# A change to a kernel

A Trainium2 kernel in raw Bass for eight cores. Each change is traced through the code before it is run; then its result is given, and at the end why.

## The inputs

From the reference program:

~~~python
kernel_name = 'mk_adj_resnorm_d2_adj_256_c4acf1'
~~~

The reference program's inputs, by name, type and shape, before any split over the cores:

~~~text
x: float32 [128, 128, 256]
adj: float32 [128, 128, 128]
L0_gnn_w_se: float32 [3, 256]
L0_gnn_b_se: float32 [3]
L0_gnn_conv1_w: float32 [256, 256, 1]
L0_gnn_bn1_g: float32 [256]
L0_gnn_bn1_b: float32 [256]
L0_gnn_bn1_m: float32 [256]
L0_gnn_bn1_v: float32 [256]
L0_gnn_conv2_w: float32 [256, 256, 17]
L0_gnn_bn2_g: float32 [256]
L0_gnn_bn2_b: float32 [256]
L0_gnn_bn2_m: float32 [256]
L0_gnn_bn2_v: float32 [256]
L0_gnn_w_msg: float32 [256, 256]
L0_gnn_b_msg: float32 [256]
L0_gnn_w_ih: float32 [768, 512]
L0_gnn_b_ih: float32 [768]
L0_gnn_w_hh: float32 [768, 256]
L0_gnn_b_hh: float32 [768]
L1_gnn_weight: float32 [256, 256]
L1_gnn_bias: float32 [256]
~~~

## The kernel

This version passes the check below. Parts that the changes do not touch are left out, as marked.

~~~python
# ... lines 1 to 3 stand in the diff
F32 = mybir.dt.float32
F32R = mybir.dt.float32r
ALU = mybir.AluOpType
ACT = mybir.ActivationFunctionType
CORES = 8
BATCH = 128
P = 128
KT = 2
D = KT * P
GB = 4
COLS = GB * P
BATCHES = BATCH // CORES
GROUPS = BATCHES // GB
PAIRS = BATCHES // 2
# ... lines 18 to 20 left out
OUTS = 16
NODE_WINDOWS = P // OUTS
WINDOW = OUTS + TAPS - 1
FREQS = WINDOW // 2
FREQ_ROWS = 2 * FREQS
ROWS = P
WINDOWS = NODE_WINDOWS * FREQ_ROWS // ROWS
OPACK = P // TAPS
OGROUPS = -(-D // OPACK)
OPAD = OGROUPS * OPACK + 1
OSTEP = -(-OGROUPS // PAIRS)
TAP_BANKS = 3
OFIRST = 2
Y_BUFFERS = 3
WEIGHTS_FREE, ROWS_FREE, FIRST_FREE = 6, 8, 12
SE = 3
SE_ROWS = 2 * 32 + SE
# ... lines 38 to 43 left out
W_OUT = D + SE_COLS
WARM_UP = 10
def wait(engine, semaphore, count):
    if not isinstance(count, int) or count > 0:
        engine.wait_ge(semaphore, count)
def rounded_parts(engine, chain, high, low, value):
    sem, n = chain
    engine.tensor_copy(high, value).then_inc(sem, 1)
    engine.wait_ge(sem, n + 1)
    engine.tensor_tensor(low, value, high.bitcast(F32), ALU.subtract).then_inc(sem, 1)
    return sem, n + 2
class Memory:
    START = 16512
    FREQ_BYTES = 2 * OPAD * 4
    BLOCK = FREQS * FREQ_BYTES
# ... lines 59 to 64 stand in the diff
        self.nc = nc
        self.free = [list(span) for span in free]
    def __call__(self, name, shape, dt=F32):
        size = 4
        for n in shape[1:]:
            size *= n
        for span in self.free:
            if span[0] + size <= span[1]:
                offset = span[0]
                span[0] += -(-size // 32) * 32
                return self.nc.alloc_sbuf_tensor_at(name, shape, dt, offset=offset)
        raise ValueError(f"no room for {name}: {size} of {self.free}")
def layer_tensors(nc):
# ... lines 78 to 93 left out
    for front, plan in zip(fronts, plans):
        end = front
        for free, tensors in plan.items():
            memory = Memory(nc, [(end, front + free * Memory.FREQ_BYTES)])
# ... lines 98 to 100 left out
        rest.append((end, front + Memory.BLOCK))
    t["s_nodes"] = Memory(nc, [(Memory.KEPT, Memory.END)])("s_nodes", [P, BATCHES, SE_COLS])
    vectors = Memory(nc, [(Memory.VECTORS, Memory.KEPT)])
    for name, shape in (("ident", [P, P]), ("se_mask", [P, SE_HALF]), ("bmsg", [P, D]), ("bl1", [P, D]), ("bn2", [P, 4, KT]),
                        ("bg_raw", [P, 8, KT]), ("bg", [P, 4, KT])):
        t[name] = vectors(name, shape)
    work = Memory(nc, [(Memory.WORK, Memory.VECTORS)])
    for name, shape in (("w_msg_raw", [P, KT, D]), ("w_hh_raw", [P, KT, 3 * D]), ("w_ih_raw", [P, 2 * KT, 3 * D]),
                        ("inv_raw", [ROWS, WINDOWS, P]), ("mean_matrix", [P, P])):
        t[name] = work(name, shape)
    t["w_1_raw"] = t["w_msg_raw"]
# ... lines 112 to 147 stand in the diff
        s_w_in = sem("conv1_loaded")
        s_se_in = sem("se_bias_loaded")
        s_dft = sem("row_dft_loaded")
        s_tdft = sem("tap_dft_loaded")
# ... lines 152 to 162 left out
        s_hh = sem("h_high")
        s_hl = sem("h_low")
        s_f = sem("spectrum_done")
        s_s = sem("spectrum_copied")
# ... lines 167 to 181 stand in the diff
                cols = slice((q % 2) * 2 * P, (q % 2 + 1) * 2 * P)
                sp.dma_start(x[q % 2][:], xT[q // 2][:, :, cols].rearrange("k p c -> p k c")).then_inc(s_x[q % 2], 16)
            def load_taps(q, first=0):
                if q >= 2:
                    sp.wait_ge(s_tm, groups(q - 2)[-1] + 1)
                sp.dma_start(taps_in[q % 2][:, first:len(groups(q))], taps[:, groups(q)[first]:groups(q)[-1] + 1]).then_inc(s_taps[q % 2], 16)
            sp.dma_start(tdft[:], tap_dft).then_inc(s_tdft, 16)
            sp.dma_start(taps_in[0][:, 0:OFIRST], taps[:, 0:OFIRST]).then_inc(s_taps_first, 16)
            sp.dma_start(bn[:, 0:4], bn1).then_inc(s_bn_in, 16)
            sp.dma_start(ident[:], identity).then_inc(s_ident, 16)
            sp.dma_start(w_raw[:, :, 0:D], conv1_wT).then_inc(s_w_in, 16)
            sp.wait_ge(s_pool, 5)
            sp.dma_start(w_raw[:, :, D:D + SE], w_seT.rearrange("(k p) m -> p k m", p=P)[:, :, 0:SE]).then_inc(s_w_in, 16)
            for row in (0, 32):
                sp.dma_start(se_raw[row:row + 1, 0:SE], se_bias[0:SE].rearrange("s o -> o s")).then_inc(s_se_in, 16)
            load_taps(0, OFIRST)
            load_x(0)
            sp.dma_start(dft_raw[:], row_dft).then_inc(s_dft, 16)
            load_x(1)
            load_taps(1)
# ... lines 202 to 209 stand in the diff
            pool.memset(w_raw[:, :, D:W_OUT], 0.0).then_inc(s_pool, 1)
            pool.memset(se_raw[:], 0.0).then_inc(s_pool, 1)
            pool.wait_ge(s_pool, 5)
            pool.wait_ge(s_bn_in, 16)
            for n, (to, of, other, op) in enumerate(((3, 3, 4, ALU.add), (3, 3, 5, ALU.pow), (0, 0, 3, ALU.mult),
                                                     (2, 2, 0, ALU.mult), (1, 1, 2, ALU.subtract))):
                pool.tensor_tensor(bn[:, to], bn[:, of], bn[:, other], op).then_inc(s_bn, 1)
                pool.wait_ge(s_bn, n + 1)
# ... lines 218 to 225 stand in the diff
                    act.wait_ge(s_c, 2 * (q - 1))
                act.activation(xp[q % 2][0][:], x[q % 2][:], ACT.Copy).then_inc(s_xh, 1)
            def taps_high(of):
                for g in of:
                    act.wait_ge(s_tm, g + 1)
                    act.activation(weights_of(0, g), transformed(g), ACT.Copy).then_inc(s_th, 1)
            def h_high(q):
                for b in range(2 * q, 2 * q + 2):
                    act.wait_ge(s_c, b + 1)
                    if q >= 2:
                        act.wait_ge(s_f, KT * (q - 1))
                    act.activation(hp[q % 2][0][:, b % 2, :], c_banks[b % 3][:, 0:D], ACT.Relu).then_inc(s_hh, 1)
            taps_high(groups(0)[:OFIRST])
            x_high(0)
            taps_high(groups(0)[OFIRST:])
            x_high(1)
            h_high(0)
            for q in range(PAIRS):
                if q + 2 < PAIRS:
                    x_high(q + 2)
# ... lines 246 to 257 stand in the diff
                    dve.tensor_tensor(weights_of(1, g), transformed(g), weights_of(0, g).bitcast(F32), ALU.subtract).then_inc(s_tl, 1)
            dve.wait_ge(s_pool, 3)
            dve.memset(ones[:].bitcast(F32), 0.0).then_inc(s_w, 1)
            dve.wait_ge(s_w, 1)
            for row in (0, 32):
                dve.tensor_copy(ones[row:row + 1, :], all_ones[row:row + 1, :]).then_inc(s_w, 1)
            dve.wait_ge(s_ident, 16)
            dve.wait_ge(s_bn, 5)
            for n in range(2):
                for k in range(KT):
                    at = n * D + k * P
                    dve.tensor_scalar(diag[:, at:at + P], ident[:], bn[:, n, k:k + 1], None, ALU.mult).then_inc(s_diag, 1)
            taps_low(groups(0)[:OFIRST])
            dve.wait_ge(s_bc, 1)
            dve.tensor_copy(bias[:, 0:D], b_bank[:, D:2 * D]).then_inc(s_w, 1)
            dve.wait_ge(s_se_in, 32)
            dve.tensor_copy(bias[:, D:W_OUT], se_raw[:]).then_inc(s_w, 1)
            dve.wait_ge(s_w, 5)
            dve.tensor_tensor(bias[32:64, 0:D], b_bank[32:64, D:2 * D], bias[32:64, 0:D].bitcast(F32), ALU.subtract).then_inc(s_w, 1)
            dve.tensor_tensor(bias[32:64, D:W_OUT], se_raw[32:64, :], bias[32:64, D:W_OUT].bitcast(F32), ALU.subtract).then_inc(s_w, 1)
            dve.wait_ge(s_w_in, 32)
            for k in range(KT):
                dve.tensor_tensor(w_raw[:, k, 0:D], w_raw[:, k, 0:D], b_bank[:, 0:D], ALU.mult).then_inc(s_w, 1)
            dve.wait_ge(s_w, 7 + KT)
            chain = rounded_parts(dve, (s_w, 7 + KT), w[0][:], w[1][:], w_raw[:])
            assert chain[1] == CONV1_SPLIT
            dve.wait_ge(s_dft, 16)
            chain = rounded_parts(dve, chain, dft[0][:], dft[1][:], dft_raw[:])
            assert chain[1] == SETUP
            def h_low(q):
                for b in range(2 * q, 2 * q + 2):
                    dve.wait_ge(s_hh, b + 1)
                    dve.tensor_copy(s_nodes[:, b, :], c_banks[b % 3][:, D:W_OUT])
                    dve.scalar_tensor_tensor(hp[q % 2][1][:, b % 2, :], c_banks[b % 3][:, 0:D], 0.0,
                                             hp[q % 2][0][:, b % 2, :].bitcast(F32), ALU.max, ALU.subtract).then_inc(s_hl, 1)
            taps_low(groups(0)[OFIRST:])
            h_low(0)
# ... lines 295 to 302 stand in the diff
                for b in range(2):
                    wait(pe, s_hl, 2 * q + b - 2)
                    to = c_banks[(2 * q + b) % 3][:, 0:W_OUT]
                    n = 0
                    for l, r in ((0, 0), (0, 1), (1, 0)):
                        for k in range(KT):
                            nc.tensor.matmul(to, xp[i][l][:, k, b * P:(b + 1) * P], w[r][:, k, :], start=n == 0, stop=False)
                            n += 1
                    nc.tensor.matmul(to, ones[:], bias[:], start=False, stop=True).then_inc(s_c, 1)
            def taps_of(q, of):
                for g in of:
                    wait(pe, s_tl, g - TAP_BANKS + 1)
                    for k in range(KT):
                        rows = slice(k * FREQ_ROWS, (k + 1) * FREQ_ROWS)
                        mm = nc.tensor.matmul(transformed(g)[:, rows], taps_in[q % 2][:, g - groups(q)[0], k * P:(k + 1) * P],
                                              tdft[:], start=True, stop=True)
                    mm.then_inc(s_tm, 1)
            def dft_of(q):
                i = q % 2
                pe.wait_ge(s_hl, 2 * (q + 1))
                if q == 0:
                    pe.wait_ge(s_w, SETUP)
                for k in range(KT):
                    if q >= 1:
                        pe.wait_ge(s_s, KT * (q - 1) + k + 1)
# ... lines 328 to 331 left out
                    mm.then_inc(s_f, 1)
# ... lines 333 to 346 left out
            for q in range(PAIRS):
                if q + 1 < PAIRS:
                    conv1(q + 1)
# ... lines 350 to 357 stand in the diff
            return memory("gl_" + name, shape, dt)
        def sem(name):
            return ctx.enter_context(nc.semaphore("gl_" + name))
        def bank(name):
# ... lines 362 to 368 stand in the diff
        s_high, s_low, s_square = (work_space(f"s_{name}", [P, BATCHES, SE]) for name in ("high", "low", "square"))
        norm, norm_high, norm_low = (work_space(f"s_norm{part}", [P, BATCHES]) for part in ("", "_high", "_low"))
        w_msg, w_ih, w_hh, w_1, inv, msgp = ([ready[f"{name}_{part}"] for part in ("high", "low")]
                                             for name in ("w_msg", "w_ih", "w_hh", "w_1", "inv", "msg"))
        ident, bmsg, bl1, bn_raw, bg_raw, bg = (ready[name] for name in ("ident", "bmsg", "bl1", "bn2", "bg_raw", "bg"))
        s_nodes, se_mask, turned, spread = (ready[name] for name in ("s_nodes", "se_mask", "se_turned", "se_spread"))
        x = [ready[f"x_{i}"] for i in range(2)]
        xp = [[ready[f"x{i}_{part}"] for part in ("high", "low")] for i in range(2)]
        e, a, adj, a_parts = (ready[name] for name in ("e", "a", "adj", "a_parts"))
        ap = [a_parts[:, part] for part in range(2)]
        minus_half = sb("minus_half", [P, GB])
        eps = sb("eps", [P, GB])
        carrier = sb("wait_carrier", [P, 1])
        yf = [sb(f"spectra_in_{j}", [ROWS, 2 * WINDOWS, D]) for j in range(2)]
        yfp = pair("yf", [ROWS, 2 * WINDOWS, D])
        xc = sb("xc", [P, KT, COLS])
        xcp = [pair(f"xc{i}", [P, KT, COLS]) for i in range(2)]
        adj_o = sb("adj_o", [P, COLS])
        adjp = pair("adj", [P, COLS])
        nmpp = [pair(f"nmp{i}", [P, KT, COLS]) for i in range(2)]
# ... lines 389 to 391 left out
        hn = sb("hn", [P, COLS])
        u = sb("u", [P, KT, COLS])
        stats = sb("stats", [P, 3, GB, 6])
        moments = sb("moments", [P, 3, GB, 2])
        rstd = sb("rstd", [P, 3, GB])
        shift = sb("shift", [P, 2, GB])
        x2 = sb("x2", [P, GB, D])
        x2b = sb("x2b", [P, GB, D])
        up = pair("u", [P, KT, COLS])
        supp = pair("sup", [P, GB, D])
        y = sb("y", [P, GB, D])
# ... lines 403 to 408 stand in the diff
        mean_bank = work[4]
        nmp = [e, a]
        msg_sum = [e, a]
        def msg_banks(m):
            return (gate_banks[0], gate_banks[2]) if m == 1 else (work[0], work[1])
        def conv_banks(m):
            return (work[0], work[1]) if m else (work[3], work[4])
        def bank_r(g, k):
            return work[1] if (g, k) == (0, 1) else gate_banks[k]
        def bank_z(g, k):
            return work[0] if (g, k) == (0, 0) else gate_banks[2 * k]
# ... lines 420 to 442 left out
        def yf_parts(m, j):
            place = yfp if j == 0 else nmpp[m % 2 if m else 1]
            return [t[:] if j == 0 else t[:].rearrange("p k (b d) -> p (k b) d", d=D) for t in place]
        def nmp_sums(k, h):
# ... lines 447 to 452 stand in the diff
        s_mm = sem("products_done")
        s_b = sem("b_copied")
        s_y = sem("products_summed")
# ... lines 456 to 458 left out
        s_mean_matrix = sem("mean_matrix_set")
# ... lines 460 to 470 left out
        s_yf = [sem(f"spectra_loaded_{j}") for j in range(2)]
        s_adj = sem("adj_loaded")
        s_adjo = sem("adj_o_loaded")
        S = {}
# ... lines 475 to 483 left out
        block = ctx.enter_context(nc.Block())
# ... lines 485 to 493 left out
        def raw(piece):
            name, part = pieces[piece]
            return ready[name + "_raw"][:, part]
# ... lines 497 to 505 stand in the diff
        @block.sync
        def _(sp):
            def load_x(m):
                wait(sp, S["u_done"], KT * (m - 1))
                sp.dma_start(x[m % 2][:], xT[m].rearrange("k p c -> p k c")).then_inc(s_x[m % 2], 16)
            def load_adj(m):
                wait(sp, S["a"], m)
# ... lines 513 to 520 stand in the diff
            to = products_f.rearrange("b w f r o -> (b w) f r o")
            for f in range(FREQS):
                if f == ROWS_FREE:
                    sp.wait_ge(s_mm, ROWS_FREE)
                    load_x(0)
                if f == FIRST_FREE:
                    sp.wait_ge(s_mm, FIRST_FREE)
                    load_adj(0)
                    load_x(1)
                sp.wait_ge(s_y, 2 * (f + 1))
                sp.dma_start(to[:, f], yf_out[f % Y_BUFFERS][:]).then_inc(stored[f % Y_BUFFERS], 16)
                if f < len(pieces):
                    name, part = pieces[f]
                    src = sources[name].rearrange("(k p) m -> p k m", p=P)[:, part]
                    if f == W_1:
                        sp.wait_ge(s_wl, split_after[W_MSG] + 1)
                    sp.dma_start(raw(f), src).then_inc(s_load[f], 16)
            for i in range(Y_BUFFERS):
                sp.wait_ge(stored[i], 16 * len(range(i, FREQS, Y_BUFFERS)))
# ... lines 540 to 542 left out
            def step(g, i, now, ahead, behind, last):
# ... lines 544 to 549 left out
                if behind:
                    wait(sp, S["adj_low"], g - 1)
                    sp.dma_start(adj_o[:], adjT[g - 1]).then_inc(s_adjo, 16)
                if last:
                    for batches in result_parts(g - 2):
                        cut = slice(batches.start, batches.stop)
                        if g - 2 == GROUPS - 2:
                            sp.wait_ge(S["res_beside"], GB)
                        else:
                            sp.wait_ge(S["res"], GB * min(g - 2, GROUPS - 2) + batches.stop)
                        sp.dma_start(out[bass.ts(g - 2, GB)][cut].rearrange("b n d -> n b d"), res_of(g - 2)[:, cut]).then_inc(s_out, 16)
            steps(step)
            sp.wait_ge(s_out, 16 * (GROUPS + 1))
        @block.gpsimd
        def _(pool):
            def spread_lines(m):
                half, cut = (m * GB) // SE_HALF, slice((m * GB) % SE_HALF, (m * GB) % SE_HALF + GB)
                pool.wait_ge(s_turned_in, 1)
                wait(pool, S["pe_dist"], m)
# ... lines 569 to 577 stand in the diff
                    pool.memset(bg_raw[:, 6, :], -0.5).then_inc(s_chain, 1)
                if f == 5:
                    pool.wait_ge(s_chain, 2)
                    pool.tensor_tensor(bn_raw[:, 3], bn_raw[:, 3], bg_raw[:, 6], ALU.pow).then_inc(s_chain, 1)
# ... lines 582 to 586 left out
                if f == 7:
                    pool.wait_ge(s_chain, 5)
                    pool.tensor_tensor(bn_raw[:, 1], bn_raw[:, 1], bn_raw[:, 2], ALU.subtract).then_inc(s_chain, 1)
# ... lines 590 to 600 left out
            pool.wait_ge(s_mm, FREQS)
# ... lines 602 to 605 left out
            def step(g, i, now, ahead, behind, last):
                def adj_low():
                    pool.wait_ge(S["adj_high"], g)
                    high, low = adj_parts(g - 1)
                    pool.tensor_tensor(low, adj_o[:], high.bitcast(F32), ALU.subtract).then_inc(S["adj_low"], 1)
                def biased_rows():
                    if now:
                        wait(pool, S["y"], 2 * (g - 1))
# ... lines 614 to 641 left out
                if behind and now:
                    adj_low()
            steps(step)
# ... lines 645 to 653 stand in the diff
                act.activation(xp[m % 2][0][:], x[m % 2][:], ACT.Copy).then_inc(S["x_high"], 1)
            def messages_high(m):
                for h in range(2):
                    act.wait_ge(S["msg_sum"], KT * m + h + 1)
                    wait(act, S["pe_nmp"], KT * m)
                    act.activation(msgp[0][:, h, :], msg_sum[h][:], ACT.Relu).then_inc(S["msg_high"], 1)
            def exponentials(m):
                act.wait_ge(S["pe_dist"], m + 1)
                act.wait_ge(S["msg_low"], KT * (m + 1))
                act.activation(e[:], work[2][:], ACT.Exp).then_inc(S["e"], 1)
            def neighbours_high(m):
                for k in range(KT):
                    act.wait_ge(S["pe_nmp"], KT * m + k + 1)
                    for h in range(2):
                        act.activation(nmp_of(k, h), nmp_sums(k, h)[:, 1], ACT.Copy).then_inc(S["nmp_part"], 1)
                for k in range(KT):
                    act.wait_ge(S["nmp_sum"], GB * m + 2 * (k + 1))
                    act.activation(nmpp[m % 2][0][:, k, :], nmp[k][:], ACT.Copy).then_inc(S["nmp_high"], 1)
            def spectra_high(m, j):
                act.wait_ge(s_yf[j], 16 * (m + 1))
                if j == 0:
                    wait(act, S["pe_yf"], 2 * m - 1)
                else:
                    wait(act, S["pe_yf"], 2 * m)
                    wait(act, S["pe_z"], KT * (m - 1))
                act.activation(yf_parts(m, j)[0], yf[j][:], ACT.Copy).then_inc(S["yf_high"], 1)
            def conv_nodes(m, j):
                act.wait_ge(S["pe_yf"], 2 * m + j + 1)
                act.activation(xc[:, j, :], conv_banks(m)[j][:], ACT.Copy).then_inc(S["conv_nodes"], 1)
            def conv_high(m):
                for k in range(KT):
                    act.wait_ge(S["xc_sum"], KT * m + k + 1)
                    act.activation(xc[:, k, :], xc[:, k, :], ACT.Relu, bias=bn_raw[:, 1, k:k + 1]).then_inc(S["xc"], 1)
# ... lines 687 to 694 stand in the diff
                act.wait_ge(s_mm, f + 1)
                wait(act, s_y, 2 * (f - 1))
                parts = slice(1, 2) if f == 0 else slice(0, 2)
                act.activation(b_copy[f % 2][:, parts], b_banks[f % 2][:, parts], ACT.Copy).then_inc(s_b, 1)
                for piece in turns.get(f, ()):
# ... lines 700 to 703 left out
                    act.activation(split(piece, "high"), raw(piece), ACT.Copy).then_inc(s_wh, 1)
                if f == FIRST_FREE - 3:
                    x_high(0)
                if f == FIRST_FREE - 1:
                    act.wait_ge(s_turned, 1)
                    act.activation(turned[:].rearrange("p h n -> p (h n)"), work[2][:], ACT.Copy).then_inc(s_turned_in, 1)
# ... lines 710 to 724 left out
            def step(g, i, now, ahead, behind, last):
                def gate_tanh(k):
                    act.wait_ge(S["pe_r"], KT * g + k + 1)
                    if k == 0:
                        wait(act, S["n_done"], KT * g)
                    act.activation(r[:, k, :], bank_r(g, k)[:], ACT.Tanh, bias=bg[:, 0, k:k + 1], scale=0.5).then_inc(S["r_tanh"], 1)
                def hidden_half(k):
                    act.wait_ge(S["pe_hn"], KT * g + k + 1)
                    wait(act, S["rn"], KT * g + k)
                    act.activation(hn[:], gate_banks[1 + k][:], ACT.Identity, bias=bg[:, 3, k:k + 1], scale=0.5).then_inc(S["hn_half"], 1)
                def candidate(k):
                    act.wait_ge(S["n_in"], KT * g + k + 1)
                    if k == 0:
                        wait(act, S["nx"], KT * g)
# ... lines 739 to 820 left out
        def _(dve):
# ... lines 822 to 857 left out
            def message_sums(m):
                dve.wait_ge(S["pe_msg"], m + 1)
                wait(dve, S["nmp_low"], KT * m)
# ... lines 861 to 863 left out
            def messages_low(m):
                for h in range(2):
                    dve.wait_ge(S["msg_high"], KT * m + h + 1)
                    dve.scalar_tensor_tensor(msgp[1][:, h, :], msg_sum[h][:], 0.0, msgp[0][:, h, :].bitcast(F32), ALU.max, ALU.subtract).then_inc(S["msg_low"], 1)
            def adjacency(m):
# ... lines 869 to 875 left out
                dve.tensor_tensor(ap[1], a[:], ap[0].bitcast(F32), ALU.subtract).then_inc(S["a_low"], 1)
            def neighbours_low(m):
# ... lines 878 to 881 left out
                for k in range(KT):
                    dve.wait_ge(S["nmp_high"], KT * m + k + 1)
                    dve.tensor_tensor(nmpp[m % 2][1][:, k, :], nmp[k][:], nmpp[m % 2][0][:, k, :].bitcast(F32), ALU.subtract).then_inc(S["nmp_low"], 1)
            def x_low(m):
                dve.wait_ge(S["x_high"], m + 1)
                dve.tensor_tensor(xp[m % 2][1][:], x[m % 2][:], xp[m % 2][0][:].bitcast(F32), ALU.subtract).then_inc(S["x_low"], 1)
            def conv_low(m):
                dve.wait_ge(S["xc_high"], m + 1)
                dve.tensor_tensor(xcp[m % 2][1][:], xc[:], xcp[m % 2][0][:].bitcast(F32), ALU.subtract).then_inc(S["xc_low"], 1)
            def spectra_low(m, j):
                dve.wait_ge(S["yf_high"], 2 * m + j + 1)
                high, low = yf_parts(m, j)
                dve.tensor_tensor(low, yf[j][:], high.bitcast(F32), ALU.subtract).then_inc(S["yf_low"], 1)
            def conv_sums(m):
                dve.wait_ge(S["pe_convT"], m + 1)
# ... lines 897 to 904 stand in the diff
                if f >= Y_BUFFERS:
                    dve.wait_ge(stored[f % Y_BUFFERS], 16 * (f // Y_BUFFERS))
                to = yf_out[f % Y_BUFFERS]
                if f == 0:
                    dve.tensor_copy(to[:, 0, :], a_sum[:, 0, :]).then_inc(s_y, 1)
                    dve.tensor_copy(to[:, 1, :], b_sum[:, 1, :]).then_inc(s_y, 1)
                else:
                    dve.tensor_tensor(to[:, 0, :], a_sum[:, 0, :], b_sum[:, 1, :], ALU.subtract).then_inc(s_y, 1)
                    dve.tensor_tensor(to[:, 1, :], a_sum[:, 1, :], b_sum[:, 0, :], ALU.add).then_inc(s_y, 1)
# ... lines 914 to 917 left out
                if f == CENTRE_TURN:
                    dve.wait_ge(s_mean, 1)
                    for k in range(KT):
                        dve.tensor_tensor(raw(W_1)[:, k], raw(W_1)[:, k], mean_bank[:, 0:D], ALU.subtract).then_inc(s_centred, 1)
                    dve.wait_ge(s_centred, KT)
                for piece in turns.get(f, ()):
                    dve.wait_ge(s_wh, split_after[piece] + 1)
                    dve.tensor_tensor(split(piece, "low"), raw(piece), split(piece, "high").bitcast(F32), ALU.subtract).then_inc(s_wl, 1)
# ... lines 926 to 943 left out
            def step(g, i, now, ahead, behind, last):
# ... lines 945 to 956 left out
                def blend(k):
# ... lines 958 to 963 left out
                    for part, (cut, _) in enumerate(z_parts(g, k)):
                        if part == 1:
                            u_low(g, 0)
                        done = KT * g + k + 1 + part
# ... lines 968 to 1026 left out
                if behind:
                    if now:
                        u_low(g - 1, 1)
                        dve.wait_ge(S["rstd"], g)
                        wait(dve, S["x2b"], GB * (g - 1))
                        for b in range(GB):
                            dve.tensor_scalar(x2[:, b, :], row_banks(now)[b // 2][:, (b % 2) * D:(b % 2 + 1) * D],
                                              moments[:, 0, b, 0:1], rstd[:, 0, b:b + 1], ALU.subtract, ALU.mult).then_inc(S["x2"], 1)
# ... lines 1035 to 1069 left out
        @block.tensor
        def _(pe):
            def products(out_, pairs, first=True, last=True):
                calls = [c for l, r_ in pairs for c in ((l[0], r_[0]), (l[0], r_[1]), (l[1], r_[0]))]
                for j, (l, r_) in enumerate(calls):
                    mm = nc.tensor.matmul(out_, l, r_, start=first and j == 0, stop=last and j == len(calls) - 1)
                return mm
# ... lines 1077 to 1098 stand in the diff
                            j += 1
                mm.then_inc(s_mm, 1)
            def turn_lines():
                pe.wait_ge(s_lines, 20)
                for part, lines in enumerate((left, right)):
                    for half in range(2):
                        mm = nc.tensor.transpose(work[2][:, bass.ts(2 * part + half, P)],
                                                 lines[:, bass.ts(half, SE_HALF), :].rearrange("p b r -> p (b r)"), ident[:])
                mm.then_inc(s_turned, 1)
            def message(m):
                pe.wait_ge(S["x_low"], m + 1)
                for b in range(GB):
                    to = msg_banks(m)[b // 2][:, (b % 2) * D:(b % 2 + 1) * D]
                    mm = products(to, [([p[:, k, b * P:(b + 1) * P] for p in xp[m % 2]], [p[:, k, :] for p in w_msg]) for k in range(KT)])
                mm.then_inc(S["pe_msg"], 1)
            def distances(m):
                pe.wait_ge(S["spread"], m + 1)
                wait(pe, S["e"], m)
                nc.tensor.matmul(work[2][:], turned[:, (m * GB) // SE_HALF, :], spread[:], start=True, stop=True).then_inc(S["pe_dist"], 1)
            def transform_back(m, j):
                pe.wait_ge(S["yf_low"], 2 * m + j + 1)
                parts = [p.rearrange("r (b w) o -> r w b o", w=WINDOWS) for p in yf_parts(m, j)]
                products(conv_banks(m)[j][:].rearrange("p (b o) -> p b o", b=2),
                         [([p[:, v, :] for p in inv], [p[:, v] for p in parts]) for v in range(WINDOWS)]).then_inc(S["pe_yf"], 1)
# ... lines 1123 to 1129 left out
            def neighbour_sums(m):
                pe.wait_ge(S["a_low"], m + 1)
                pe.wait_ge(S["msg_low"], KT * (m + 1))
                for k in range(KT):
                    for b in range(GB):
                        cols = slice(b * P, (b + 1) * P)
                        d0 = (b % 2) * D + k * P
                        to = nmp_banks[k][b // 2][:, (b % 2) * D:(b % 2 + 1) * D]
                        high, low = [p[:, b // 2, d0:d0 + P] for p in msgp]
# ... lines 1139 to 1144 stand in the diff
                    pe.wait_ge(s_load[W_1], 16)
                    pe.wait_ge(s_mean_matrix, 1)
                    for k in range(KT):
                        mm = nc.tensor.matmul(mean_bank[:, 0:D], ready["mean_matrix"][:], raw(W_1)[:, k], start=k == 0, stop=k == KT - 1)
# ... lines 1149 to 1176 left out
            products(gate_banks[1][:], x_terms(0, 2 * KT)).then_inc(S["pe_hn"], 1)
# ... lines 1178 to 1180 left out
            def step(g, i, now, ahead, behind, last):
                def gate_r(k):
                    if k == 0:
                        wait(pe, S["n_in"], KT * g)
# ... lines 1185 to 1328 left out
def _fourier_constants():
# ... lines 1330 to 1332 left out
        both = np.stack([np.cos(angle), sign * np.sin(angle)], axis=2)
        both[:, 0, 1] = np.cos(np.pi * at)
        return both.reshape(len(at), FREQ_ROWS)
    tap_dft = np.zeros((P, FREQ_ROWS, OPACK))
    for o in range(OPACK):
        tap_dft[o * TAPS:(o + 1) * TAPS, :, o] = waves(np.arange(TAPS), 1)
    row_dft = np.zeros((P, FREQ_ROWS, NODE_WINDOWS))
# ... lines 1340 to 1343 left out
    weight = np.full(FREQ_ROWS, 2.0)
# ... lines 1345 to 1347 left out
        v, part = divmod(w, NODE_WINDOWS // WINDOWS)
# ... lines 1349 to 1352 left out
def _layouts(inputs):
# ... lines 1354 to 1360 left out
    taps = np.zeros((P, OGROUPS, D), conv2.dtype)
    taps[0:OPACK * TAPS] = padded.reshape(OGROUPS, OPACK, D, TAPS).transpose(1, 3, 0, 2).reshape(OPACK * TAPS, OGROUPS, D)
    bn1 = [cols(c["L0_gnn_bn1_" + name]) for name in "gbmv"]
# ... lines 1364 to 1366 left out
    w_se, b_se = c["L0_gnn_w_se"], c["L0_gnn_b_se"]
    w_seT = np.zeros((D, SE_ROWS), w_se.dtype)
    se_bias = np.zeros((P, 1), b_se.dtype)
# ... lines 1370 to 1394 left out
def kernel(**inputs):
# ... lines 1396 to 1405 left out
    products_f = nc.dram_tensor("products_f", (BATCHES, NODE_WINDOWS, FREQS, 2, D), F32, kind="Internal").ap()
    blocks = Memory(nc, [(Memory.START, Memory.WORK)])
    weights = [blocks(f"taps_spectrum_{part}", [P, KT * FREQ_ROWS, OPAD], F32R) for part in ("high", "low")]
    spectra = blocks("spectra", [P, KT, FREQ_ROWS, P])
    ready, work, free = layer_tensors(nc)
    sources = {"w_msg": t["w_msgT"], "w_se": t["w_seT"], "w_hh": t["w_hhT"], "w_ih": t["w_ihT"], "w_1": t["w_l1"],
               "ident": t["identity"], "bse": t["se_bias"], "bmsg": t["msg_bias"], "bl1": t["l1_bias"],
               "bg_raw": t["gate_bias"], "bn2": t["bn2"], "inverse": t["inverse_dft"]}
    transform_rows_and_taps(nc, t["xT"], t["conv1_wT"], t["bn1"], t["identity"], t["row_dft"], t["taps"], t["tap_dft"],
                            weights, spectra)
# ... lines 1416 to 1418 left out
~~~

## The check

Each version is built for the chip and then run in the instruction-level simulator with its race detector on. The run must end, and the outputs must be finite and agree with the reference within bounds. A version can fail by a data race, a semaphore race, a deadlock, NaN or inf, wrong values, a read of memory that it has not written, or a refusal by the build. The simulator fills memory that was never written with NaN and refuses most reads of bytes that still belong to an earlier tile.

## Change 1, to the kernel above

~~~diff
--- before.py
+++ after.py
@@ -1,3 +1,4 @@
+from collections import namedtuple
 from contextlib import ExitStack
 import concourse.bass as bass
 from concourse import mybir
@@ -59,6 +60,7 @@
     SPECTRA = START + 2 * KT * BLOCK
     WORK = SPECTRA + KT * FREQ_ROWS * P * 4
     END = 229344
+    HF = WORK + 22016
     KEPT = END - 256
     VECTORS = KEPT - 2752
     def __init__(self, nc, free):
@@ -112,36 +114,34 @@
     rest[-1] = (rest[-1][0], Memory.VECTORS)
     return t, work, rest
 FIRST_STAGE = {}
+RowsStage = namedtuple("RowsStage", "sync gpsimd scalar vector tensor spectrum sums s_f s_s s_tm s_th s_tl")
 def transform_rows_and_taps(nc, *tensors):
     FIRST_STAGE["tensors"] = tensors
-def rows_and_taps(nc, xT, conv1_wT, bn1, identity, row_dft, taps, tap_dft, weights, spectra, w_seT, se_bias, s_nodes):
-    with ExitStack() as ctx:
-        memory = Memory(nc, [(Memory.WORK, Memory.KEPT)])
-        def sb(name, shape, dt=F32):
+def rows_and_taps(nc, ctx, banks, xT, conv1_wT, bn1, identity, row_dft, taps, tap_dft, weights, spectra, w_seT, se_bias, s_nodes):
+    if True:
+        lower = Memory(nc, [(Memory.WORK, Memory.HF)])
+        upper = Memory(nc, [(Memory.HF, Memory.KEPT)])
+        def sb(name, shape, dt=F32, memory=upper):
             return memory("tr_" + name, shape, dt)
         def sem(name):
             return ctx.enter_context(nc.semaphore("tr_" + name))
-        def bank(name):
-            return ctx.enter_context(nc.psum_tensor("tr_" + name, [P, COLS], F32))
         w_raw = sb("conv1_raw", [P, KT, W_OUT])
         w = [sb(f"conv1_{part}", [P, KT, W_OUT], F32R) for part in ("high", "low")]
+        x = [sb(f"x_{i}", [P, KT, 2 * P]) for i in range(2)]
+        xp = [[sb(f"x_{part}_{i}", [P, KT, 2 * P], F32R) for part in ("high", "low")] for i in range(2)]
         se_raw = sb("se_bias", [P, SE_COLS])
         bn = sb("bn1", [P, 6, KT])
         ident = sb("identity", [P, P])
         diag = sb("diagonals", [P, 2 * D])
         bias = sb("bn1_shift", [P, W_OUT], F32R)
-        ones = sb("ones_rows", [P, P], F32R)
         all_ones = sb("all_ones", [P, P])
-        dft_raw = sb("row_dft_raw", [P, COLS // 2])
-        dft = [sb(f"row_dft_{part}", [P, COLS // 2], F32R) for part in ("high", "low")]
-        x = [sb(f"x_{i}", [P, KT, 2 * P]) for i in range(2)]
-        xp = [[sb(f"x_{part}_{i}", [P, KT, 2 * P], F32R) for part in ("high", "low")] for i in range(2)]
-        hp = [[sb(f"h_{part}_{i}", [P, 2, D], F32R) for part in ("high", "low")] for i in range(2)]
         tdft = sb("tap_dft", [P, FREQ_ROWS * OPACK])
-        taps_in = [sb(f"taps_{i}", [P, OSTEP, D]) for i in range(2)]
-        c_banks = [bank(f"conv1_{i}") for i in range(3)]
-        f_banks = [bank(f"rows_{k}") for k in range(KT)]
-        t_banks = [bank(f"taps_{i}") for i in range(TAP_BANKS)]
+        taps_in = [sb(f"taps_{i}", [P, OSTEP, D], memory=lower) for i in range(2)]
+        hp = [[sb(f"h_{part}_{i}", [P, 2, D], F32R, lower) for part in ("high", "low")] for i in range(2)]
+        dft_raw = sb("row_dft_raw", [P, COLS // 2], memory=lower)
+        dft = [sb(f"row_dft_{part}", [P, COLS // 2], F32R, lower) for part in ("high", "low")]
+        ones = sb("ones_rows", [P, P], F32R, lower)
+        c_banks, f_banks, t_banks = banks
         b_bank = c_banks[2]
         s_bn_in = sem("bn1_loaded")
         s_ident = sem("identity_loaded")
@@ -167,15 +167,19 @@
         s_tm = sem("taps_transformed")
         s_th = sem("taps_high")
         s_tl = sem("taps_low")
-        block = ctx.enter_context(nc.Block())
         def groups(q):
             return range(q * OSTEP, min((q + 1) * OSTEP, OGROUPS))
+        def sums(k):
+            return f_banks[k][:].rearrange("p (b r w) -> p b r w", b=2, r=FREQ_ROWS)
+        def spectrum(act, q, k):
+            act.wait_ge(s_f, KT * q + k + 1)
+            act.activation(spectra[:, k, :, bass.ts(q, 2 * NODE_WINDOWS)].rearrange("p r (b w) -> p b r w", b=2),
+                           sums(k), ACT.Copy).then_inc(s_s, 1)
         def transformed(g):
             return t_banks[g % TAP_BANKS][:, 0:KT * FREQ_ROWS * OPACK].rearrange("p (r o) -> p r o", o=OPACK)
         def weights_of(part, g):
             return weights[part][:, :, bass.ts(g, OPACK)]
-        @block.sync
-        def _(sp):
+        def sync(sp):
             def load_x(q):
                 if q >= 2:
                     sp.wait_ge(s_xl, q - 1)
@@ -202,8 +206,7 @@
             for q in range(2, PAIRS):
                 load_x(q)
                 load_taps(q)
-        @block.gpsimd
-        def _(pool):
+        def gpsimd(pool):
             pool.memset(all_ones[:], 1.0).then_inc(s_pool, 1)
             pool.memset(bn[:, 4, :], EPS).then_inc(s_pool, 1)
             pool.memset(bn[:, 5, :], -0.5).then_inc(s_pool, 1)
@@ -218,8 +221,7 @@
             for q in range(PAIRS):
                 pool.wait_ge(s_xh, q + 1)
                 pool.tensor_tensor(xp[q % 2][1][:], x[q % 2][:], xp[q % 2][0][:].bitcast(F32), ALU.subtract).then_inc(s_xl, 1)
-        @block.scalar
-        def _(act):
+        def scalar(act):
             def x_high(q):
                 act.wait_ge(s_x[q % 2], 16 * (q // 2 + 1))
                 if q >= 2:
@@ -246,12 +248,10 @@
                 if q + 1 < PAIRS:
                     h_high(q + 1)
                     taps_high(groups(q + 1))
-                for k in range(KT):
-                    act.wait_ge(s_f, KT * q + k + 1)
-                    act.activation(spectra[:, k, :, bass.ts(q, 2 * NODE_WINDOWS)].rearrange("p r (b w) -> p b r w", b=2),
-                                   f_banks[k][:].rearrange("p (b r w) -> p b r w", b=2, r=FREQ_ROWS), ACT.Copy).then_inc(s_s, 1)
-        @block.vector
-        def _(dve):
+                if q + 1 < PAIRS:
+                    for k in range(KT):
+                        spectrum(act, q, k)
+        def vector(dve):
             def taps_low(of):
                 for g in of:
                     dve.wait_ge(s_th, g + 1)
@@ -295,8 +295,7 @@
             for q in range(1, PAIRS):
                 h_low(q)
                 taps_low(groups(q))
-        @block.tensor
-        def _(pe):
+        def tensor(pe):
             def conv1(q):
                 i = q % 2
                 pe.wait_ge(s_xl, q + 1)
@@ -350,8 +349,8 @@
                     pe.wait_ge(s_taps[(q + 1) % 2], 16 * ((q + 1) // 2 + 1))
                     taps_of(q + 1, groups(q + 1))
                 dft_of(q)
+        return RowsStage(sync, gpsimd, scalar, vector, tensor, spectrum, sums, s_f, s_s, s_tm, s_th, s_tl)
 def products_and_layers(nc, weights, spectra, ready, work_space, free, xT, adjT, sources, products_f, out):
-    rows_and_taps(nc, *FIRST_STAGE["tensors"], sources["w_se"], sources["bse"], ready["s_nodes"])
     with ExitStack() as ctx:
         memory = Memory(nc, free)
         def sb(name, shape, dt=F32):
@@ -362,7 +361,8 @@
             return ctx.enter_context(nc.psum_tensor("gl_" + name, [P, COLS], F32))
         def pair(name, shape):
             return [sb(f"{name}_{part}", shape, F32R) for part in ("high", "low")]
-        hf = [[work_space(f"hf_{part}_{i}", [P, KT, 2, P], F32R) for part in ("high", "low")] for i in range(2)]
+        hf_both = [work_space(f"hf_{part}", [P, KT, 4, P], F32R) for part in ("high", "low")]
+        hf = [[t_[:, :, 2 * i:2 * i + 2, :] for t_ in hf_both] for i in range(2)]
         b_copy = [work_space(f"b_copy_{i}", [P, 2, D]) for i in range(2)]
         yf_out = [work_space(f"yf_out_{i}", [P, 2, D]) for i in range(Y_BUFFERS)]
         left, right = (work_space(name, [P, BATCHES, SE_LINES]) for name in ("se_left", "se_right"))
@@ -403,6 +403,8 @@
         res = sb("res", [P, GB, D])
         gate_banks = [bank(f"gate_{i}") for i in range(3)]
         work = [bank(f"work_{i}") for i in range(5)]
+        rows = rows_and_taps(nc, ctx, ((work[3], gate_banks[1], gate_banks[0]), (work[2], work[4]), (gate_banks[2], work[0], work[1])),
+                             *FIRST_STAGE["tensors"], sources["w_se"], sources["bse"], ready["s_nodes"])
         nmp_banks = [(work[3], work[4]), (work[2], gate_banks[1])]
         a_banks = [b_[:].rearrange("p (r o) -> p r o", r=2) for b_ in (work[3], gate_banks[0])]
         b_banks = [b_[:].rearrange("p (r o) -> p r o", r=2) for b_ in (gate_banks[1], gate_banks[2])]
@@ -447,6 +449,7 @@
             return nmp_banks[k][h][:].rearrange("p (b s n) -> p s b n", b=2, s=2)
         def nmp_of(k, h):
             return nmp[k][:, h * D:(h + 1) * D].rearrange("p (b n) -> p b n", b=2)
+        s_hh_first = sem("hf_high_first")
         s_hh = sem("hf_high")
         s_hl_first = sem("hf_low_first")
         s_hl = sem("hf_low")
@@ -497,9 +500,14 @@
         def split(piece, which):
             name, part = pieces[piece]
             return ready[f"{name}_{which}"][:, part]
+        EARLY = 2 * NODE_WINDOWS * (PAIRS - 1)
+        def first_rows(part, f):
+            return hf[f][part][:, :, :, 0:EARLY], spectra[:, :, 2 * f:2 * f + 2, 0:EARLY]
+        def last_pair(part, k):
+            return hf_both[part][:, k, :, EARLY:P].rearrange("p r (b w) -> p b r w", b=2), rows.sums(k)[:, :, 0:4, :]
         def low_rows(engine, f, done):
-            engine.wait_ge(s_hh, f + 1)
-            engine.tensor_tensor(hf[f % 2][1][:], spectra[:, :, 2 * f:2 * f + 2, :], hf[f % 2][0][:].bitcast(F32), ALU.subtract).then_inc(done, 1)
+            engine.wait_ge(s_hh, f - 1)
+            engine.tensor_tensor(hf[f % 2][1], spectra[:, :, 2 * f:2 * f + 2, :], hf[f % 2][0].bitcast(F32), ALU.subtract).then_inc(done, 1)
         def steps(step):
             for g in range(GROUPS + 2):
                 step(g, g % 2, g < GROUPS, g + 1 < GROUPS, 0 <= g - 1 < GROUPS, 0 <= g - 2)
@@ -513,8 +521,11 @@
                 sp.dma_start(adj[:], adjT[m]).then_inc(s_adj, 16)
             def load_spectra(m, j):
                 wait(sp, S["yf_low"], 2 * (m - 1) + j + 1)
-                rows = products_f[bass.ts(2 * m + j, 2)].rearrange("b (v w) f r o -> (w f r) (b v) o", v=WINDOWS)
-                sp.dma_start(yf[j][:], rows).then_inc(s_yf[j], 16)
+                spectrum = products_f[bass.ts(2 * m + j, 2)].rearrange("b (v w) f r o -> (w f r) (b v) o", v=WINDOWS)
+                sp.dma_start(yf[j][:], spectrum).then_inc(s_yf[j], 16)
+            rows.sync(sp)
+            sp.wait_ge(rows.s_f, KT * PAIRS)
+            sp.wait_ge(rows.s_tl, OGROUPS)
             for name in small:
                 sp.dma_start(ready[name][:], sources[name]).then_inc(s_vec, 16)
             sp.dma_start(ready["inv_raw"][:], sources["inverse"]).then_inc(s_inv_in, 16)
@@ -569,9 +580,11 @@
                 pool.tensor_tensor(spread[:].rearrange("p (b n) -> p b n", b=GB),
                                    turned[:, 2 + half, :].bitcast(F32).unsqueeze(1).broadcast_to([P, GB, P]),
                                    se_mask[:, cut].unsqueeze(2).broadcast_to([P, GB, P]), ALU.mult).then_inc(S["spread"], 1)
-            pool.memset(ready["mean_matrix"][:], 1.0 / D).then_inc(s_mean_matrix, 1)
+            rows.gpsimd(pool)
             for f in range(2, FREQS):
                 low_rows(pool, f, s_hl)
+                if f == 3:
+                    pool.memset(ready["mean_matrix"][:], 1.0 / D).then_inc(s_mean_matrix, 1)
                 if f == 4:
                     pool.wait_ge(s_vec, 16 * len(small))
                     pool.tensor_scalar(bn_raw[:, 3], bn_raw[:, 3], EPS, None, ALU.add).then_inc(s_chain, 1)
@@ -645,9 +658,8 @@
         @block.scalar
         def _(act):
             def high_rows(f):
-                if f >= 2:
-                    act.wait_ge(s_mm, f - 1)
-                act.activation(hf[f % 2][0][:], spectra[:, :, 2 * f:2 * f + 2, :], ACT.Copy).then_inc(s_hh, 1)
+                act.wait_ge(s_mm, f - 1)
+                act.activation(hf[f % 2][0], spectra[:, :, 2 * f:2 * f + 2, :], ACT.Copy).then_inc(s_hh, 1)
             def x_high(m):
                 act.wait_ge(s_x[m % 2], 16 * (m // 2 + 1))
                 wait(act, S["pe_z"], KT * (m - 1))
@@ -687,8 +699,20 @@
                 act.wait_ge(S["xc"], KT * (m + 1))
                 wait(act, S["pe_z"], KT * (m - 1))
                 act.activation(xcp[m % 2][0][:], xc[:], ACT.Copy).then_inc(S["xc_high"], 1)
-            high_rows(0)
-            high_rows(1)
+            rows.scalar(act)
+            act.wait_ge(rows.s_s, KT * (PAIRS - 1))
+            for f in range(2):
+                to, of = first_rows(0, f)
+                act.activation(to, of, ACT.Copy).then_inc(s_hh_first, 1)
+            for k in range(KT):
+                act.wait_ge(rows.s_f, KT * (PAIRS - 1) + k + 1)
+                for b in range(2):
+                    to, of = last_pair(0, k)
+                    act.activation(to[:, b], of[:, b], ACT.Copy).then_inc(s_hh_first, 1)
+            for k in range(KT):
+                act.wait_ge(s_hl_first, 2 + 2 * (k + 1))
+                rows.spectrum(act, PAIRS - 1, k)
+            act.wait_ge(rows.s_s, KT * PAIRS)
             for f in range(FREQS):
                 if f + 2 < FREQS:
                     high_rows(f + 2)
@@ -897,8 +921,16 @@
                 dve.wait_ge(S["x_high"], m + 1)
                 for k in range(KT):
                     dve.scalar_tensor_tensor(xc[:, k, :], conv_banks(m)[k][:], bn_raw[:, 0, k:k + 1], x[m % 2][:, k, :], ALU.mult, ALU.add).then_inc(S["xc_sum"], 1)
-            low_rows(dve, 0, s_hl_first)
-            low_rows(dve, 1, s_hl_first)
+            rows.vector(dve)
+            for f in range(2):
+                dve.wait_ge(s_hh_first, f + 1)
+                (to, of), (high, _) = first_rows(1, f), first_rows(0, f)
+                dve.tensor_tensor(to, of, high.bitcast(F32), ALU.subtract).then_inc(s_hl_first, 1)
+            for k in range(KT):
+                dve.wait_ge(s_hh_first, 2 + 2 * (k + 1))
+                (to, of), (high, _) = last_pair(1, k), last_pair(0, k)
+                for b in range(2):
+                    dve.tensor_tensor(to[:, b], of[:, b], high[:, b].bitcast(F32), ALU.subtract).then_inc(s_hl_first, 1)
             for f in range(FREQS):
                 a_sum, b_sum = a_banks[f % 2], b_copy[f % 2]
                 dve.wait_ge(s_b, f + 1)
@@ -1077,22 +1109,29 @@
             def weight(w, k, m):
                 return [p[:, k, m * P:(m + 1) * P] for p in w]
             def x_terms(i, m):
-                return [(weight(w_hh, k, m), rows(xp[i], k)) for k in range(KT)]
+                return [(weight(w_hh, k, m), row_parts(xp[i], k)) for k in range(KT)]
             def conv_terms(i, m):
-                return [(weight(w_ih, k, m), rows(xcp[i], k)) for k in range(KT)]
+                return [(weight(w_ih, k, m), row_parts(xcp[i], k)) for k in range(KT)]
             def neighbour_terms(i, m):
-                return [(weight(w_ih, KT + k, m), rows(nmpp[i], k)) for k in range(KT)]
-            def rows(pair_, k):
+                return [(weight(w_ih, KT + k, m), row_parts(nmpp[i], k)) for k in range(KT)]
+            def row_parts(pair_, k):
                 return [p[:, k, :] for p in pair_]
             def multiply(f):
-                pe.wait_ge(s_hh, f + 1)
+                if f == 0:
+                    pe.wait_ge(rows.s_th, OGROUPS)
+                    pe.wait_ge(s_hh_first, 6)
+                wait(pe, s_hh, f - 1)
                 wait(pe, s_y, 2 * (f - 1))
                 for r_, bank_ in ((0, a_banks[f % 2]), (1, b_banks[f % 2])):
                     parts = slice(r_, r_ + 1) if f == 0 else slice(0, 2)
                     j = 0
                     for l, m in ((0, 0), (0, 1), (1, 0)):
+                        if (f, r_, m) == (0, 0, 1):
+                            pe.wait_ge(rows.s_tl, OGROUPS)
                         if (r_, l) == (0, 1):
-                            pe.wait_ge(s_hl_first if f < 2 else s_hl, f + 1 if f < 2 else f - 1)
+                            if f == 0:
+                                pe.wait_ge(s_hl_first, 6)
+                            wait(pe, s_hl, f - 1)
                         for k in range(KT):
                             cut = slice(k * FREQ_ROWS + 2 * f + parts.start, k * FREQ_ROWS + 2 * f + parts.stop)
                             mm = nc.tensor.matmul(bank_[:, parts], hf[f % 2][l][:, k, r_, :], weights[m][:, cut, 0:D], start=j == 0, stop=j == 5)
@@ -1139,6 +1178,7 @@
                         nc.tensor.matmul(to.rearrange("p (s n) -> p s n", s=2), high, a_parts[:, :, cols], start=True, stop=False)
                         mm = nc.tensor.matmul(to[:, 0:P], low, ap[0][:, cols], start=False, stop=True)
                     mm.then_inc(S["pe_nmp"], 1)
+            rows.tensor(pe)
             for f in range(FREQS):
                 multiply(f)
                 if f == MEAN_TURN:
~~~

### Trace

1. Hunks in order.
   - The import adds namedtuple.
   - `HF = WORK + 22016` is new.
   - `rows_and_taps` loses its block and its own banks. It takes `ctx` and `banks`, splits its buffers into `lower` and `upper`, and returns engine functions.
   - The last pair's spectrum copy leaves `scalar`.
   - `hf` becomes views of `hf_both`.
   - `rows` is built from `work` and `gate_banks`.
   - `s_hh_first`, `first_rows` and `last_pair` are new, and `low_rows` uses a shifted count.
   - Sync, pool, act, dve and pe each run the rows function first. Sync adds two waits.
   - The mean_matrix memset moves to f == 3.
   - `multiply` gets new waits, and `rows` on the PE becomes `row_parts`.

2. Constants. The `f_banks` pattern gives 512 = 2 * FREQ_ROWS * 8, so FREQ_ROWS = 32 and FREQS = 16. Then WINDOW = 32 or 33; 32 gives TAPS = 17, OPACK = 7, OGROUPS = 37, OPAD = 260, OSTEP = 5, PAIRS = 8. FREQ_BYTES = 2080 and BLOCK = 33280. SPECTRA = 149632, WORK = 182400, HF = 204416, KEPT = 229088, VECTORS = 226336.

3. Does `lower` fit? It is 22016 bytes.
   - taps_in: 2 * 5120 = 10240; hp: 4 * 2048 = 8192.
   - dft_raw 1024, dft 2048, ones 512.
   - The total is 22016, an exact fit.

4. Does `upper` fit in 24672? With SE_COLS = 4 (s_nodes fills 256 bytes), W_OUT = 260.
   - w_raw ends at 2080, w at 6240, x at 10336, xp at 18528, se_raw at 18560.
   - bn ends at 18624, ident at 19136, diag at 21184, bias at 22240 (1040 padded to 1056), all_ones at 22752, tdft at 23648. It fits.

5. Where does `hf_both` land? The `work` allocator has already given w_msg_raw 2048, w_hh_raw 6144, w_ih_raw 12288, inv_raw 1024 and mean_matrix 512, which is 22016. So hf high covers HF+0..4096 (w_raw and w[0]), and hf low covers 4096..8192 (the tail of w[0], w[1], and x[0] from 6240).

6. Can hf be written while those bytes are still read? ACT writes first after `act.wait_ge(rows.s_s, KT * (PAIRS - 1))`, which is 14. Spectrum(6) waited for s_f 14, from dft_of(6). The PE issues conv1(7) before dft_of(6), and matmuls complete in program order, so every read of w is over. x[0] was last filled for q = 6. Its readers, act and pool, finish before s_xl 7, and conv1(7) waits for 8. DVE's low writes follow s_hh_first, hence the same point. This overlap is ordered.

7. The next work buffers are b_copy at 8192..12288, yf_out at 12288..18432, then se lines and norms over the tail of xp, se_raw, bn, ident, diag and the start of bias. Both come after conv1(7) and pool's s_xl 8. Most writers of the SE lines are in left-out lines. Pool work inside its f loop follows low_rows(2), and DVE work inside its loop follows s_b.

8. Do the sync loads hit live bytes? `inv_raw` lies on dft_raw and dft, and `small` lies on the bias tail, all_ones and tdft. `sp.wait_ge(rows.s_f, KT * PAIRS)` needs 16, so dft_of(7) and conv1(7) are finished. `sp.wait_ge(rows.s_tl, OGROUPS)` needs 37, so all tap transforms are finished. Later piece loads over taps_in and hp are behind both waits. Closed.

9. mean_matrix lies exactly on `ones`. The memset now follows low_rows(3), which waits for s_hh 2, itself after s_mm 2 on act. Could the PE need it too early? `s_load[W_1]` is issued only after s_y 2*(W_1+1), so the mean turn is already later than multiply(1). There is no cycle, and work[4] (mean_bank) is written only after act finished reading it as f_banks[1].

10. PSUM. c_banks = work3, gate1, gate0; f_banks = work2, work4; t_banks = gate2, work0, work1. All eight are distinct. multiply(0) writes work3 and gate1. Their last conv readers are batches 15 and 13, and dft_of(7) waits for s_hl 16. multiply(1) writes gate0 (batch 14, the same wait) and gate2, whose last tap group is 36. That one is covered by `pe.wait_ge(rows.s_tl, OGROUPS)` inside multiply(0).

11. Do ACT and DVE read one f bank together?
    - ACT copies k=0 in two halves, bringing s_hh_first to 4, then k=1 brings it to 6.
    - DVE reads k=0 after 4, while ACT may be on k=1, another bank.
    - ACT returns to k=0 only after s_hl_first 4 (2 from first rows, 2 from k=0), while DVE reads k=1.
    - ACT takes k=1 after 6. No pair meets on a bank, and the PE has no more dft writes.

12. Are the values right? EARLY = 16 * 7 = 112. first_rows copies columns 0..111 of rows 2f, 2f+1. last_pair fills 112..127 of rows 0..3, from sums rows 0..3 with column b*8+w, the same mapping as `spectrum`. hf[0] is rows 0..1 and hf[1] is rows 2..3. All columns are written before multiply(0), which waits for s_hh_first 6 and, before l = 1, s_hl_first 6.

13. Later trips. f=2: act waits for s_mm 1 and writes hf[0] high, making s_hh 1. Pool waits for 1, and its low write makes s_hl 1. The PE waits for s_hh 1, s_y 2 and s_hl 1. f=15: s_mm 14, s_hh 14, s_hl 14. f=1 needs no count beyond the first six. The old wait used f+1 because rows 0 and 1 incremented s_hh; the shift by two agrees.

14. Does full `spectra` reach high_rows(2)? `act.wait_ge(rows.s_s, KT * PAIRS)` stands before the loop, and pool inherits that order through s_hh.

15. Deadlock? dft_of(7) needs s_s 13 and 14, given by spectrum(6) before act leaves rows.scalar. Act then needs s_f 15 and 16, DVE needs s_hh_first, and act needs s_hl_first. Each is produced earlier on its queue, so the chain ends.

16. Operands. first_rows has three free dimensions (k, r, 112) on ACT and DVE. The Trainium skill's opcode notes on scalar operands give tensor_tensor three 3-D patterns, and operand dims beyond the partition are separate step pairs. last_pair is split by b, leaving two. DVE takes only one PSUM input, `of`, with high in SBUF. Pool touches only SBUF.

17. s_nodes is written by a `tensor_copy` with no increment, and the block boundary behind it is gone. Each copy stands before an incrementing DVE instruction (s_hl) on a strict FIFO queue, and DVE's first-row increments come later still. Act and pool pass s_hl_first before the f loop's work. Its readers are left out.

18. The name `rows` now holds a tuple of functions. The printed calls become `row_parts`, and load_spectra uses another local. Calls in left-out lines cannot be seen. Semaphores of both stages now coexist below a limit; that total cannot be formed.

19. Weighing: no fault follows from the printed lines. The riskiest access is the DVE and ACT reading of f_banks for the last pair, closed by `act.wait_ge(s_hl_first, 2 + 2 * (k + 1))`. Next is hf over w and x[0], closed by the s_s wait of 14. The forecast is a pass, with some doubt from unseen lines and the semaphore total.

Verdict before the run: it passes the check (chance of passing: 85 in 100).

### Result

The version passed the check.

## Why change 1 passed

A near version failed with a data race:

~~~text
PsumBankConflict: PSUM bank conflict (core 0): DVE READ(gl_work_2) and the earlier Activation READ(gl_work_2) both use PSUM bank 5, partitions 0-31, and nothing orders them: the earlier instruction is Activation instruction #82 and engine DVE is only synchronized with Activation instructions through #79.
Prior Instruction I-665 : ACT Activation wait:S[tr_spectrum_done]>=15 out=[dt.float32@spectra_51_set+112:[[8192, 128], [8, 2], [128, 32], [1, 8]]] in=[dt.float32@gl_work_2_set:[[512, 128], [1, 512]], 0, 1, 0] func=ActivationFunctionType.Copy  update:S[tr_spectrum_copied]++1
[cut]
~~~

From that version to this one:

~~~diff
--- before.py
+++ after.py
@@ -711,4 +711,5 @@
                     act.activation(to[:, b], of[:, b], ACT.Copy).then_inc(s_hh_first, 1)
             for k in range(KT):
+                act.wait_ge(s_hl_first, 2 + 2 * (k + 1))
                 rows.spectrum(act, PAIRS - 1, k)
             act.wait_ge(rows.s_s, KT * PAIRS)
~~~

The place most easily broken is the last pair's shared PSUM reading. `last_pair` makes both engines read `f_banks` directly: ACT for the high parts, DVE for the low parts, and then ACT again through `rows.spectrum`. `f_banks[0]` is `work[2]`, the message's gl_work_2.

The near version lacked only `act.wait_ge(s_hl_first, 2 + 2 * (k + 1))`. Its ACT instruction #82 waits for spectrum_done >= 15, which is `KT * (PAIRS - 1) + 1`, so it is the spectrum copy for k = 0. The DVE read is cut from the message. It is likely the low subtraction for k = 0, which waits for `s_hh_first` 4. Two copies for k = 1 follow that increment on ACT, which fits "through #79" and a clash at #82. `s_f` was already met, so nothing held ACT back.

With the wait, ACT rereads bank k = 0 only at `s_hl_first` 4 and bank k = 1 at 6. Those are the counts after DVE's two reads of each bank. In the other direction DVE waits for `s_hh_first` 4 and 6.

The rule comes from the message and the PSUM page alike: two engines on one bank and quadrant must be ordered, even when both only read. The chip was not run.

The trace in hindsight. The forecast was right. Step 11 decided it, with the correct counts, and step 19 named the same wait.

Step 8 is false in "`inv_raw` lies on dft_raw and dft". It starts 20480 bytes above WORK and ends at 21504, exactly the second `dft` buffer; `dft_raw` is at 18432 to 19456.

Step 17 is false in "Act and pool pass s_hl_first". No printed pool line waits on it; `low_rows` waits for `s_hh`, which ACT raises only after its own `s_hl_first` waits.

Step 9's "already later than multiply(1)" rests on `W_1`, whose value is not printed. It needs `W_1` to be at least 1, which fits the sync engine's wait for the split of `W_MSG` before it loads `W_1`. The pass settles the unseen calls, the semaphore total and the `s_nodes` readers for the check only.

To carry over. When a stage's PSUM bank comes to be read by two engines, list every read of that bank on both, rereads included, and find what orders each handover from one engine to the other, because two reads of one bank and quadrant also conflict.
